# A change to a kernel

A Trainium2 kernel in raw Bass. Each change is traced through the code before it is run; then its result is given, and at the end why.

## The kernel

This version passes the check below. Parts that the changes do not touch are left out, as marked.

~~~python
from contextlib import ExitStack
import numpy as np
import concourse.bass as bass
from concourse import mybir
ALU = mybir.AluOpType
ACT = mybir.ActivationFunctionType
F32 = mybir.dt.float32
F32R = mybir.dt.float32r
I32 = mybir.dt.int32
P = 128
HEADS = 16
LN_EPS = 1e-5
MASKED = -float(2 ** 100)
RSQRT_SEED = float(0x5F3759DF)
NORM_STEPS = 16
def wait(engine, semaphore, count):
    if count > 0:
        engine.wait_ge(semaphore, count)
def shared_room(nc, ctx, shape, *names):
    tensors = []
    for name in names[:-1]:
        with nc.sbuf_tensor(name, shape, F32R) as tensor:
            tensors.append(tensor)
    return *tensors, ctx.enter_context(nc.sbuf_tensor(names[-1], shape, F32))
def exact_product(nc, out, stationary, moving, steps, first=True, last=True):
    for n in steps:
        (s_high, s_low), (m_high, m_low) = stationary(n), moving(n)
        nc.tensor.matmul(out, s_high, m_high, start=first and n == steps[0], stop=False)
        nc.tensor.matmul(out, s_high, m_low, start=False, stop=False)
        done = nc.tensor.matmul(out, s_low, m_high, start=False, stop=last and n == steps[-1])
    return done
def gated_layer(nc, x, ctxT, mask, g_xattn, wqT, bq, wkT, bk, wvT, bv, woT, bo, g_ffn, ffn_wT, mu_k, mu_r, x1, mask_bias, out):
    B, S, D = x.shape
    H = HEADS
    DH = D // H
    SCALE = float(DH) ** -0.5
    T = S // P
    K = D // P
    HG = P // DH
    N = B * H
    LAG = 3
    VALUES = 8
    PAIR = HG // 2
    RING = 5
    SIDE, QUARTERS = 32, 4
    BY_DMA = 3
    MOVES = 16 * QUARTERS * QUARTERS
    assert T == 4 and K == 4 and HG == 4 and H == 16
    MASK_ROW, MAX_ROW, ROWS = 96, 98, 100
    PT_AT = {0: 0, 1: 512, 3: 896, 2: 1024}
    PT_SETS = [[0], [1, 3], [2]]
    PT_COLS = [(0, 512), (512, 1024), (1024, 1280)]
    LATE = S - P
    with ExitStack() as ctx:
        def sb(name, shape, dt=F32):
            return ctx.enter_context(nc.sbuf_tensor(name, shape, dt))
        def psum(name):
            return ctx.enter_context(nc.psum_tensor(name, [P, 512], F32))
        def sem(name):
            return ctx.enter_context(nc.semaphore(name))
        def rooms(*names):
            return zip(*(shared_room(nc, ctx, [P, K, S], *(f"{name}_{part}" for name in names)) for part in ("high", "low")))
        w, ffn_w, mix = {}, {}, {}
        w["q"], mix["k"], _ = rooms("wq", "mix_k", "wq_room")
# ... lines 65 to 83 left out
        with nc.sbuf_tensor("kact", [P, 2, K, S], F32R) as kact_parts:
# ... lines 85 to 103 left out
        mu_rest = sb("mu_rest", [P, 2, K])
        ffn_gate = sb("ffn_gate", [P, 2])
        x_in = x_room[1]
        natural = {b: x_in if b % 2 == 0 or b == B + 1 else wo_room[0] for b in range(B + 1, 2 * B)}
        ffn_xT = {j: x_room[0] if j < BY_DMA else attn_room[j % 2] for j in range(B)}
        earlier, mixed = tiles[:, 0:2, :], tiles[:, 2:4, :]
        score_ps = [psum(f"score_ps{n}") for n in range(2)]
        prob_ps = [psum(f"prob_ps{n}") for n in range(2)]
        proj_ps = [psum(f"proj_ps{n}") for n in range(2)]
        value_ps = psum("value_ps")
        sum_ps = psum("sum_ps")
        w_loaded = {n: sem(f"w{n}_loaded") for n in "qvo"}
        w_high, w_low = ({n: sem(f"w{n}_{part}") for n in "qkvo"} for part in ("high", "low"))
        ffn_loaded = {n: sem(f"ffn_w{n}_loaded") for n in "krv"}
        ffn_high, ffn_low = sem("ffn_w_high"), {n: sem(f"ffn_w{n}_low") for n in "krv"}
        gate_loaded, gate_ready = sem("gate_loaded"), sem("gate_ready")
        mu_loaded, ffn_gate_loaded, ffn_gate_tanh, ffn_ready = sem("mu_loaded"), sem("ffn_gate_loaded"), sem("ffn_gate_tanh"), sem("ffn_ready")
        columns_loaded, bo_loaded = sem("columns_loaded"), sem("bo_loaded")
        mask_loaded, mask_scaled, mask_stored = sem("mask_loaded"), sem("mask_scaled"), sem("mask_stored")
        ident_ready = sem("ident_ready")
        pool_const, eps_set, stacks_set, bo_ready = sem("pool_const"), sem("eps_set"), sem("stacks_set"), sem("bo_ready")
        x_loaded = sem("x_loaded")
        ln_turned, ln_moved = sem("ln_turned"), [sem(f"ln_moved{a}") for a in range(QUARTERS)]
        bn_done, ln_stats, ln_step, ln_applied = sem("bn_done"), sem("ln_stats"), sem("ln_step"), sem("ln_applied")
        xt_done, xt_high, xt_low = sem("xt_done"), sem("xt_high"), sem("xt_low")
        variance_ready, variance_logged, seed_ready = sem("variance_ready"), sem("variance_logged"), sem("seed_ready")
        seed_step = sem("seed_step")
        x_first_loaded = [sem(f"x_first_loaded{m}") for m in range(T)]
        c_first_loaded = [sem(f"c_first_loaded{k}") for k in range(K)]
        wk_first_loaded = [sem(f"wk_first_loaded{k}") for k in range(K)]
        c_loaded = [sem(f"c_loaded{k}") for k in range(K)]
        c_high, c_low = sem("c_high"), sem("c_low")
        q_done, k_done, v_done, o_done = (sem(f"{n}_done") for n in "qkvo")
        q_high, k_high, q_low, k_low = sem("q_high"), sem("k_high"), sem("q_low"), sem("k_low")
        v_copied = sem("v_copied")
        q_stacked = [[sem(f"q_stacked{n}_{a}") for a in range(2)] for n in range(2)]
        k_stacked = [[sem(f"k_stacked{n}_{a}") for a in range(2)] for n in range(2)]
        scores_done, scores_read = sem("scores_done"), sem("scores_read")
        max_moved, max_high, max_split = sem("max_moved"), sem("max_high"), sem("max_split")
        max_turned, max_copied = sem("max_turned"), sem("max_copied")
        max_stacked = [[sem(f"max_stacked{n}_{a}") for a in range(2)] for n in range(2)]
        probs_done, exp_done, masked, summed = sem("probs_done"), sem("exp_done"), sem("masked"), sem("summed")
        values_done, logged, inverted = sem("values_done"), sem("logged"), sem("inverted")
        corrected, refined, normalised = sem("corrected"), sem("refined"), sem("normalised")
        attn_high, attn_low = sem("attn_high"), sem("attn_low")
        res_loaded = [sem(f"res_loaded{m}") for m in range(T)]
        res_ready, o_added = sem("res_ready"), sem("o_added")
        x1_stored = [sem(f"x1_stored{m}") for m in range(T)]
        xt_copied, zeroed, scaled = sem("xt_copied"), sem("zeroed"), sem("scaled")
        x_turned, x_moved = sem("x_turned"), sem("x_moved")
        x_mix_loaded = [sem(f"x_mix_loaded{n}") for n in range(2)]
        mixed_done, mix_high, mix_low = sem("mixed_done"), sem("mix_high"), sem("mix_low")
        fk_done, fr_done, fv_done = sem("fk_done"), sem("fr_done"), sem("fv_done")
        relu_done, square_done = sem("relu_done"), sem("square_done")
        kact_high, kact_low = sem("kact_high"), sem("kact_low")
        r_copied, r_ready, y_done, mix_added = sem("r_copied"), sem("r_ready"), sem("y_done"), sem("mix_added")
        mix_res_loaded = [sem(f"mix_res_loaded{m}") for m in range(T)]
        out_stored = [sem(f"out_stored{m}") for m in range(T)]
        def room(tensor, n):
            flat = tensor[:].rearrange("p a b -> p (a b)")[:, K * D * n:K * D * (n + 1)]
            return flat.rearrange("p (k n) -> p k n", k=K)
        c_raw = room(probs, 2)
        w_raw = {"q": room(probs, 0), "k": room(probs, 1), "v": attn_room[0][:], "o": attn_room[1][:]}
        y = room(probs, 2)[:, 0:2, :]
        ffn_raw = {"k": ffn_k_room[1], "r": ffn_r_room[1], "v": ffn_v_room}
        k_ps, r_ps, x_ps, v_ps = proj_ps, score_ps, prob_ps, (value_ps, sum_ps)
        WORK = {
            0: ("", "q1 2", ""),
            1: ("q1 3,k1 0", "k1 12", "k1 3"),
            2: ("v2 01", "v2 23", "v3 0"),
            3: ("v3 12", "v3 3,q2 0", "q2 1"),
            4: ("", "q2 2", ""),
            5: ("q2 3,k2 0", "k2 12", "k2 3"),
            6: ("o0- 01", "o0- 23", "o1- 0"),
            7: ("o1- 12", "o1- 3,q3 0", "q3 1"),
            8: ("", "q3 2", ""),
            9: ("q3 3,k3 0", "k3 12", "k3 3"),
            10: ("x0+,x1+", "o2- 01", "o2- 23,x2+"),
            11: ("x3+", "o3- 01", "o3- 23"),
            12: ("", "q0+ 01", ""),
            13: ("q0+ 23", "k0+ 01", "k0+ 23"),
            14: ("v0+ 01", "v0+ 23", "v1+ 0"),
            15: ("v1+ 12", "v1+ 3,q1+ 0", "q1+ 1"),
        }
        LAST_WORK = {
            N - 4: ("", "", ""),
            N - 3: ("", "fk0 0", "fk0 12"),
            N - 2: ("fk0 3", "fk1 01", "fk1 23"),
            N - 1: ("fk2 01", "fk2 23", "fk3 01"),
            N: ("", "fk3 23", "fr0 01"),
            N + 1: ("fr0 23", "fr1 01", "fr1 23"),
            N + 2: ("fr2 0", "fr2 12", "fr2 3"),
        }
        BANK = {"q0": 0, "k0": 1, "v0": 0, "v1": 1, "q1": 0, "k1": 1, "v2": 0, "v3": 1, "q2": 0, "k2": 1, "o0": 0, "o1": 1,
                "q3": 0, "k3": 1, "x0": 0, "x1": 2, "x2": 0, "x3": 2, "o2": 1, "o3": 1}
        BEFORE = {"q0": ("x2", 0), "v0": ("q0", 0), "q1": ("v0", 0), "v2": ("q1", 0), "q2": ("v2", 0), "o0": ("q2", 1),
                  "q3": ("o0", -1), "x0": ("q3", -1), "x2": ("x0", 0), "x3": ("x1", 0),
                  "k0": ("o3", -2), "v1": ("k0", 0), "k1": ("v1", 0), "v3": ("k1", 0), "k2": ("v3", 0), "o1": ("k2", 1),
                  "k3": ("o1", -1), "o2": ("k3", 1), "o3": ("o2", 0)}
        FIRST = {"k0": None, "x0": None}
        def bank(name):
            return (*proj_ps, value_ps)[BANK[name]]
        def o_bank(b, m):
            return bank(f"o{m}") if b < B - 1 else (*proj_ps, *score_ps)[m]
        def bank_before(name, b):
            if b == 0 and name in FIRST:
                return FIRST[name]
            while True:
                name, back = BEFORE[name]
                b += back
                if 0 <= b < B and (name[0] != "x" or b == 0):
                    return name, b
                if b < -2:
                    return None
        def k_stack_count(G):
            b, g = divmod(G, K)
            return 112 * b + (64 if g < 2 else 112)
        def value_block(b, g):
            return 0 if g < 2 else 1 + b % 2
        def x_tile(b, m):
            return tiles[:, m, :] if b <= B else natural[b][:, m, :]
        x_blocks = wo_room[1][:].rearrange("p t d -> p (t d)").rearrange("p (n m c) -> p n m c", m=T, c=SIDE)
        def x_row(b, m):
            return turning[:, :, 0:P] if (b, m) == (B - 1, 2) else x_io[:, (0, 1, 0, 2)[m], :]
        def as_row(here, b, m):
            return here.rearrange("p (n c) -> p n c", n=T) if (b, m) == (B - 1, 2) else here
        def quarter(tensor, a):
            return tensor[:].rearrange("p k n -> p (k n)")[:, K * P * a:K * P * a + K * P]
        def by_quarters(tensor, k):
            return tensor[:].rearrange("p k n -> p (k n)").rearrange("p (a k n) -> p a k n", a=QUARTERS, k=K)[:, :, k, :]
        def turned_on_tensor(b):
            return T * (0 if b == 0 else b - B + 1)
        def mix_tile(e):
            j, at = divmod(e, 2 * K)
            return j, "kr"[at // K], at % K
        SLOTS = range(N + LAG)
        block = ctx.enter_context(nc.Block())
        @block.sync
        def _(sp):
            def load_x(b):
                if b == 1:
                    sp.wait_ge(xt_done, T)
                elif 1 < b <= B:
                    sp.wait_ge(c_low, K * b)
                elif b == B + 1:
                    sp.wait_ge(q_done, K * B)
                elif b == B + 2:
                    sp.wait_ge(xt_done, turned_on_tensor(b))
                elif b == B + BY_DMA:
                    sp.wait_ge(o_done, T * B)
                elif b == B + BY_DMA + 1:
                    sp.wait_ge(xt_done, turned_on_tensor(b - 1))
                elif b > B:
                    sp.wait_ge(x_turned, T * (b - B - BY_DMA - 1))
                for m in range(T if b >= B else 0):
                    sp.wait_ge(x1_stored[m], 16 * (b - B + 1))
                if b >= B + BY_DMA:
                    for a in range(QUARTERS):
                        here = x1[b - B, P * a:P * a + P].rearrange("(m c) d -> c m d", c=SIDE)
                        sp.dma_start(natural[b][SIDE * a:SIDE * a + SIDE], here).then_inc(x_mix_loaded[b % 2], 16)
                elif b < B:
                    for a in range(QUARTERS):
                        here = x[b, P * a:P * a + P].rearrange("(m c) d -> c m d", c=SIDE)
                        sp.dma_start(tiles[SIDE * a:SIDE * a + SIDE], here).then_inc(x_loaded, 16)
                else:
                    here = x1[b - B].rearrange("(t p) d -> p t d", p=P)
                    sp.dma_start(tiles if b <= B else x_in[:], here).then_inc(x_loaded, 16)
            def move_normalised(b, a):
                sp.wait_ge(ln_turned, K * b)
                sp.wait_ge(q_done, K * b)
                sp.dma_start(quarter(x_room[1], a), tiles[SIDE * a:SIDE * a + SIDE]).then_inc(ln_moved[a], 16)
            def move_x(j):
                sp.wait_ge(x_turned, T * (j - BY_DMA + 1))
                if j < BY_DMA + 2:
                    sp.wait_ge(o_done, T * B)
                else:
                    sp.wait_ge(mixed_done, 2 * K * (j - 1))
                for a in range(QUARTERS):
                    for g in range(QUARTERS):
                        here = x_blocks[SIDE * a:SIDE * a + SIDE].rearrange("p (k g) m c -> p g k (m c)", g=QUARTERS)[:, g]
                        sp.dma_start(ffn_xT[j][SIDE * g:SIDE * g + SIDE, :, P * a:P * a + P], here).then_inc(x_moved, 16)
            def load_c(b, k):
                for a in range(QUARTERS):
                    sp.wait_ge(ln_moved[a], 16 * b)
                sp.dma_start(tiles[:, k, :], ctxT[b, P * k:P * k + P]).then_inc(c_loaded[k], 16)
            def stack_q(u):
                G, a = u // HG, u // 2 % 2
                heads, rows = slice(2 * a, 2 * a + 2), slice(2 * DH * a, 2 * DH * a + 2 * DH)
                sp.wait_ge(q_low, G + 1)
                if u >= 2 * HG:
                    sp.wait_ge(probs_done, 3 * (u + 2 - 2 * HG))
                for at, part in ((0, 0), (1, 0), (2, 1)):
                    sp.dma_start(q_stack[G % 2][DH * at:DH * at + DH, heads, :].bitcast(F32),
                                 staged_q[part][rows, :].bitcast(F32)).then_inc(q_stacked[G % 2][a], 16)
            def stack_k(u):
                G, a = u // HG, u // 2 % 2
                b, g = divmod(G, K)
                heads, rows = slice(2 * a, 2 * a + 2), slice(2 * DH * a, 2 * DH * a + 2 * DH)
                sp.wait_ge(k_low, G + 1)
                for at, part in ((0, 0), (1, 1), (2, 0)):
                    sp.dma_start(k_stack[G % 2][DH * at:DH * at + DH, heads, :].bitcast(F32),
# ... lines 305 to 311 left out
            def stack_maxima(q):
                n, a = q // 2 % 2, q % 2
                sp.wait_ge(max_copied, q + 1)
                if q >= 4:
                    sp.wait_ge(probs_done, 3 * (2 * q - 6))
                else:
                    sp.wait_ge(stacks_set, 4)
                sp.dma_start(q_stack[n][MAX_ROW:MAX_ROW + 2, 2 * a:2 * a + 2, :].bitcast(F32)
                             .rearrange("r j (t p) -> r (j t) p", p=P), max_rows[:]).then_inc(max_stacked[n][a], 16)
            def load_residual(b, m):
                if m == 2 and b < B - 1:
                    sp.wait_ge(x1_stored[0], 16 * (b + 1))
                elif m == 2:
                    for n in range(QUARTERS):
                        sp.wait_ge(ln_moved[n], 16 * (B - 1))
                elif b > 0:
                    sp.wait_ge(x1_stored[2 if m == 0 else m], 16 * b)
                elif m < 2:
                    sp.wait_ge(mask_stored, 16)
                sp.dma_start(x_row(b, m), as_row(x[b, P * m:P * m + P], b, m)).then_inc(res_loaded[m], 16)
            def store_x1(b, m):
                sp.wait_ge(o_added, T * b + m + 1)
                sp.dma_start(as_row(x1[b, P * m:P * m + P], b, m), x_row(b, m)).then_inc(x1_stored[m], 16)
            def load_ffn(name):
                if name in "kr":
                    sp.wait_ge(v_done, T * B)
                if name == "r":
                    sp.wait_ge(k_done, K * B)
                if name == "v":
                    sp.wait_ge(probs_done, 3 * N)
                sp.dma_start(ffn_raw[name][:], ffn_wT[name]).then_inc(ffn_loaded[name], 16)
            def load_mix_residual(j, m):
                if j == 0:
                    sp.wait_ge(probs_done, 3 * (N - HG))
                else:
                    sp.wait_ge(out_stored[m], 16 * j)
                sp.dma_start(res[:, m, :], x1[j, P * m:P * m + P]).then_inc(mix_res_loaded[m], 16)
            def store_out(j, m):
                sp.wait_ge(mix_added, T * j + m + 1)
                sp.dma_start(out[j, P * m:P * m + P], res[:, m, :]).then_inc(out_stored[m], 16)
# ... lines 352 to 460 left out
            def add_residual_bias(b, m):
                pool.wait_ge(res_loaded[m], 16 * (b + 1))
                nc.gpsimd.tensor_tensor(x_row(b, m), x_row(b, m), as_row(bo_gated[:], b, m), ALU.add).then_inc(res_ready, 1)
# ... lines 464 to 503 left out
            def low_part_c(b, k):
                pool.wait_ge(c_high, K * b + k + 1)
                nc.gpsimd.tensor_tensor(cT[1][:, k, :], tiles[:, k, :], cT[0][:, k, :].bitcast(F32), ALU.subtract
                                        ).then_inc(c_low, 1)
            def low_part_ffn(n, name, k):
                pool.wait_ge(ffn_high, n + 1)
                nc.gpsimd.tensor_tensor(ffn_w[name][1][:, k, :], ffn_raw[name][:, k, :], ffn_w[name][0][:, k, :].bitcast(F32),
                                        ALU.subtract).then_inc(ffn_low[name], 1)
            def low_part_act(j, g):
                pool.wait_ge(kact_high, K * j + g + 1)
                nc.gpsimd.tensor_tensor(kact[1][:, g, :], square[:, g, :], kact[0][:, g, :].bitcast(F32),
                                        ALU.subtract).then_inc(kact_low, 1)
# ... lines 516 to 579 left out
        def _(act):
            def apply_layernorm(b, m):
                act.wait_ge(ln_step, NORM_STEPS * (b + 1))
                here = there = x_tile(b, m)
                if 0 < b < B:
                    here = here.rearrange("p (k c g) -> p k c g", k=K, g=QUARTERS)
                    there = turning[:, m, 0:D].rearrange("p (k g c) -> p k c g", k=K, g=QUARTERS)
                nc.scalar.activation(there, here, ACT.Identity, bias=newton[:, 3, m:m + 1], scale=newton[:, 1, m:m + 1]
                                     ).then_inc(ln_applied, 1)
            def seed_deviations(b):
                act.wait_ge(ln_stats, T * (b + 1))
                act.wait_ge(eps_set, 1)
                nc.scalar.activation(newton[:, 1, :], moments[:, :, 1], ACT.Ln, bias=eps[:]).then_inc(variance_logged, 1)
                act.wait_ge(variance_logged, b + 1)
                nc.scalar.activation(newton[:, 1, :], newton[:, 1, :], ACT.Exp, scale=-0.5).then_inc(seed_ready, 1)
            def high_part_x(b, m):
                if b == 0:
                    act.wait_ge(xt_done, m + 1)
                    nc.scalar.copy(quarter(xT[0], m), bank(f"x{m}")[:]).then_inc(xt_high, 1)
                else:
                    act.wait_ge(ln_moved[m], 16 * b)
                    act.wait_ge(q_done, K * b)
                    nc.scalar.copy(quarter(xT[0], m), quarter(x_room[1], m)).then_inc(xt_high, 1)
            def high_part_q(b, g):
                G = K * b + g
                act.wait_ge(q_done, G + 1)
                if G > 0:
                    for a in range(2):
                        act.wait_ge(q_stacked[(G - 1) % 2][a], 48 * ((G - 1) // 2 + 1))
                nc.scalar.activation(staged_q[0][:], bank(f"q{g}")[:], ACT.Identity, bias=columns[:, 0, g:g + 1]
                                     ).then_inc(q_high, 1)
            def high_part_k(b, g):
                G = K * b + g
                act.wait_ge(k_done, G + 1)
                if G > 0:
                    for a in range(2):
                        act.wait_ge(k_stacked[(G - 1) % 2][a], k_stack_count(G - 1))
                nc.scalar.activation(staged_k[0][:], bank(f"k{g}")[:], ACT.Identity, bias=columns[:, 1, g:g + 1]
                                     ).then_inc(k_high, 1)
            def copy_v(b, m):
                act.wait_ge(v_done, T * b + m + 1)
                if b > 0:
                    act.wait_ge(values_done, K * (b - 1) + 2)
                turn = 1 + b % 2
                nc.scalar.copy(v[:, 0:turn + 1:turn, m, :], bank(f"v{m}")[:].rearrange("p (h n) -> p h n", h=2)
                               ).then_inc(v_copied, 1)
            def copy_maxima(q):
                act.wait_ge(max_turned, q + 1)
                if q > 0:
                    act.wait_ge(max_stacked[(q - 1) // 2 % 2][(q - 1) % 2], 16 * ((q - 1) // 4 + 1))
                nc.scalar.copy(max_rows[:], sum_ps[0:2 * PAIR * T, 0:P]).then_inc(max_copied, 1)
            def high_part_c(b, k):
                act.wait_ge(c_loaded[k], 16 * b)
                act.wait_ge(k_done, K * b)
                act.wait_ge(v_done, T * b)
                nc.scalar.copy(cT[0][:, k, :], tiles[:, k, :]).then_inc(c_high, 1)
            def exponent(u, c):
                act.wait_ge(probs_done, 3 * u + c + 1)
                if u >= RING:
                    act.wait_ge(values_done, (u - RING) // HG + 1)
                lo, hi = PT_COLS[c]
                nc.scalar.activation(probs[:, u % RING, lo:hi], prob_ps[(3 * u + c) % 2][:, 0:hi - lo], ACT.Exp, scale=SCALE
                                     ).then_inc(exp_done, 1)
            def log_sums(G):
                act.wait_ge(values_done, G + 1)
                if G > 0:
                    act.wait_ge(attn_low, G)
                nc.scalar.activation(inverse[:], sum_ps[:], ACT.Ln).then_inc(logged, 1)
            def invert_sums(G):
                act.wait_ge(logged, G + 1)
                nc.scalar.activation(inverse[:], inverse[:], ACT.Exp, scale=-1.0).then_inc(inverted, 1)
            def high_part_attn(G):
                b, g = divmod(G, K)
                act.wait_ge(normalised, G + 1)
                if g == 0 and b > 0:
                    act.wait_ge(o_done, T * b)
                nc.scalar.activation(attn[0][:, g, :], inverse[:], ACT.Identity, bias=columns[:, 2, g:g + 1]
                                     ).then_inc(attn_high, 1)
            def split_first_c(k):
                act.wait_ge(c_first_loaded[k], 16)
                nc.scalar.copy(cT[0][:, k, :], c_raw[:, k, :]).then_inc(c_high, 1)
            def split_weights(name, k):
                if name == "k":
                    act.wait_ge(wk_first_loaded[k], 16)
                else:
                    act.wait_ge(w_loaded[name], 16)
                nc.scalar.copy(w[name][0][:, k, :], w_raw[name][:, k, :]).then_inc(w_high[name], 1)
            def split_ffn(name):
                act.wait_ge(ffn_loaded[name], 16)
                nc.scalar.copy(ffn_w[name][0][:], ffn_raw[name][:]).then_inc(ffn_high, 1)
            def copy_x(j, m):
                act.wait_ge(xt_done, turned_on_tensor(B + j) + m + 1)
                if j == 0:
                    act.wait_ge(q_done, K * B)
                else:
                    act.wait_ge(mixed_done, 2 * K * j)
                here = bank(f"x{m}") if j == 0 else x_ps[m % 2]
                nc.scalar.copy(ffn_xT[j][:, :, P * m:P * m + P], here[:].rearrange("p (k n) -> p k n", k=K)
                               ).then_inc(xt_copied, 1)
            def scale_earlier(e):
                j, n, k = mix_tile(e)
                if j < BY_DMA:
                    act.wait_ge(xt_copied, T * (j + 1))
                else:
                    act.wait_ge(x_moved, MOVES * (j - BY_DMA + 1))
                act.wait_ge(zeroed, 1)
                act.wait_ge(ffn_ready, 1)
                wait(act, mixed_done, e - 1)
                col = "kr".index(n)
                nc.scalar.activation(earlier[:, e % 2, 1:S], ffn_xT[j][:, k, 0:S - 1], ACT.Identity, scale=mu_rest[:, col, k:k + 1]
                                     ).then_inc(scaled, 1)
            def high_part_mix(e):
                j, n, k = mix_tile(e)
                act.wait_ge(mixed_done, e + 1)
                if j == 0:
                    act.wait_ge({"k": q_done, "r": k_done}[n], K * B)
                else:
                    act.wait_ge({"k": fk_done, "r": fr_done}[n], K * j)
                nc.scalar.copy(mix[n][0][:, k, :], mixed[:, e % 2, :]).then_inc(mix_high, 1)
            def relu_k(j, g):
                act.wait_ge(fk_done, K * j + g + 1)
                if j == 0:
                    for a in range(2):
                        act.wait_ge(q_stacked[1][a], 48 * (N // HG // 2))
                        act.wait_ge(k_stacked[1][a], k_stack_count(N // HG - 1))
                else:
                    act.wait_ge(kact_low, K * (j - 1) + g + 1)
                nc.scalar.activation(square[:, g, :], k_ps[g % 2][:], ACT.Relu).then_inc(relu_done, 1)
            def high_part_act(j, g):
                act.wait_ge(square_done, K * j + g + 1)
                if j == 0:
                    act.wait_ge(values_done, N // HG)
                else:
                    act.wait_ge(fv_done, T * j)
                nc.scalar.copy(kact[0][:, g, :], square[:, g, :]).then_inc(kact_high, 1)
            def copy_r(m):
                act.wait_ge(fr_done, m + 1)
                act.wait_ge(probs_done, 3 * (N - HG))
                nc.scalar.copy(r_tanh[:, m, :], r_ps[m % 2][:]).then_inc(r_copied, 1)
            def gate_r(j, m):
                act.wait_ge(fr_done, T * j + m + 1)
                act.wait_ge(y_done, T * (j - 1) + m + 1)
                nc.scalar.activation(r_tanh[:, m, :], r_ps[m % 2][:], ACT.Tanh, scale=0.5).then_inc(r_ready, 1)
            def first(i, b, s):
                if 0 <= b < B and s == 12:
                    high_part_attn(K * b)
                if 2 <= i <= N and i % 2 == 0:
                    copy_maxima(i // 2 - 1)
            def second(i, b, s):
                now, has_next = 0 <= b < B, -1 <= b < B - 1
                if now and s in (1, 5, 9):
                    high_part_q(b, {1: 1, 5: 2, 9: 3}[s])
                if has_next and s == 13:
                    high_part_q(b + 1, 0)
                if has_next and b >= 0 and s == 10:
                    high_part_x(b + 1, 0)
                if has_next and b >= 0 and s == 11:
                    high_part_x(b + 1, 3)
                if now and s == 5:
                    seed_deviations(b + 1)
                if i == N + 2:
                    seed_deviations(B + 1)
                if now and s in (6, 7):
                    apply_layernorm(b + 1, 2 * (s - 6))
                if i == N - 6:
                    copy_x(0, 0)
                if i == N - 5:
                    copy_x(0, 3)
                if i in (N - 3, N - 2, N - 1):
                    scale_earlier({N - 3: 3, N - 2: 5, N - 1: 7}[i])
                if i == N - 1:
                    relu_k(0, 1)
                if i == N + 2:
                    copy_r(1)
# ... lines 754 to 867 left out
            def mix_k(j):
                e = 2 * K * j
                scale_earlier(e)
                scale_earlier(e + 1)
                high_part_mix(e)
                scale_earlier(e + 2)
                high_part_mix(e + 1)
                scale_earlier(e + 3)
                high_part_mix(e + 2)
                high_part_mix(e + 3)
# ... lines 878 to 953 left out
        def _(dve):
            def layernorm_stats(b, m):
                if b == 0:
                    dve.wait_ge(x_first_loaded[m], 16)
                elif b < B:
                    dve.wait_ge(x_loaded, 16 * QUARTERS * b)
                elif b < B + BY_DMA:
                    dve.wait_ge(x_loaded, 16 * QUARTERS * (B - 1) + 16 * (b - B + 1))
                else:
# ... lines 963 to 965 left out
            def turn_x(j, m):
                dve.wait_ge(ln_applied, T * (B + j) + m + 1)
                if j == BY_DMA:
                    dve.wait_ge(o_done, T * B)
                else:
                    dve.wait_ge(x_moved, MOVES * (j - BY_DMA))
                nc.vector.transpose(out=x_blocks[:, :, m, :], in_=natural[B + j][:, m, :].rearrange("p (n c) -> p n c", c=SIDE)
                                    ).then_inc(x_turned, 1)
            def aggregate_stats(b):
                dve.wait_ge(bn_done, T * (b + 1))
                if b > 0:
                    dve.wait_ge(ln_step, NORM_STEPS * b)
                for m in range(T):
                    nc.vector.bn_aggr(moments[:, m, :], stats[:, m, :]).then_inc(ln_stats, 1)
            def low_part_x(b, m):
                dve.wait_ge(xt_high, T * b + m + 1)
                here = bank(f"x{m}")[:] if b == 0 else quarter(x_room[1], m)
                nc.vector.tensor_tensor(quarter(xT[1], m), here, quarter(xT[0], m).bitcast(F32), ALU.subtract).then_inc(xt_low, 1)
            def turn_normalised(b, k):
                dve.wait_ge(ln_applied, T * (b + 1))
                wait(dve, ln_turned, K * b - 1 - k)
                nc.vector.transpose(out=tiles[:, :, P * k:P * k + P].rearrange("p g (m c) -> p m g c", c=SIDE),
                                    in_=turning[:, :, P * k:P * k + P].rearrange("p m (g c) -> p m g c", c=SIDE)
                                    ).then_inc(ln_turned, 1)
            def low_part_q(b, g):
                dve.wait_ge(q_high, K * b + g + 1)
                nc.vector.scalar_tensor_tensor(out=staged_q[1][:], in0=bank(f"q{g}")[:], scalar=columns[:, 0, g:g + 1],
                                               in1=staged_q[0][:].bitcast(F32), op0=ALU.add, op1=ALU.subtract
                                               ).then_inc(q_low, 1)
            def low_part_k(b, g):
                dve.wait_ge(k_high, K * b + g + 1)
                nc.vector.scalar_tensor_tensor(out=staged_k[1][:], in0=bank(f"k{g}")[:], scalar=columns[:, 1, g:g + 1],
                                               in1=staged_k[0][:].bitcast(F32), op0=ALU.add, op1=ALU.subtract
                                               ).then_inc(k_low, 1)
            def maximum(u, t):
                c = max(t - 1, 0)
                if t != 1:
                    dve.wait_ge(scores_done, 3 * u + c + 1)
                at = P if t == 1 else 0
                here = score_ps[(3 * u + c) % 2][:, at:at + P * (t + 1)]
                nc.vector.tensor_tensor_reduce(out=here, in0=here, in1=causal[:, LATE - P * t:S], scale=-1.0, scalar=3e38,
                                               op0=ALU.add, op1=ALU.min, accum_out=least[:, u // 2 % 2, T * (u % 2) + t:T * (u % 2) + t + 1]
                                               ).then_inc(scores_read, 1)
# ... lines 1009 to 1019 left out
            def correct(G):
                dve.wait_ge(inverted, G + 1)
                nc.vector.tensor_tensor(sum_ps[:], sum_ps[:], inverse[:], ALU.mult).then_inc(corrected, 1)
            def refine(G):
                dve.wait_ge(corrected, G + 1)
                nc.vector.scalar_tensor_tensor(out=inverse[:], in0=sum_ps[:], scalar=-2.0, in1=inverse[:], op0=ALU.add,
                                               op1=ALU.mult).then_inc(refined, 1)
            def normalise(G):
                dve.wait_ge(refined, G + 1)
                nc.vector.scalar_tensor_tensor(out=inverse[:], in0=value_ps[:], scalar=-1.0, in1=inverse[:], op0=ALU.mult,
                                               op1=ALU.mult).then_inc(normalised, 1)
            def low_part_attn(G):
                g = G % K
                dve.wait_ge(attn_high, G + 1)
                nc.vector.scalar_tensor_tensor(out=attn[1][:, g, :], in0=inverse[:], scalar=columns[:, 2, g:g + 1],
                                               in1=attn[0][:, g, :].bitcast(F32), op0=ALU.add, op1=ALU.subtract
                                               ).then_inc(attn_low, 1)
            def add_output(b, m):
                dve.wait_ge(o_done, T * b + m + 1)
                dve.wait_ge(res_ready, T * b + (1, 2, 4, 3)[m])
                nc.vector.scalar_tensor_tensor(out=x_row(b, m), in0=as_row(o_bank(b, m)[:], b, m), scalar=gate[:, 0:1],
                                               in1=x_row(b, m), op0=ALU.mult, op1=ALU.add).then_inc(o_added, 1)
            def split_weights(name, k):
                dve.wait_ge(w_high[name], k + 1)
                nc.vector.tensor_tensor(w[name][1][:, k, :], w_raw[name][:, k, :], w[name][0][:, k, :].bitcast(F32),
                                        ALU.subtract).then_inc(w_low[name], 1)
            def normalise_first(m):
                dve.wait_ge(ln_step, NORM_STEPS)
                nc.vector.tensor_scalar(tiles[:, m, :], tiles[:, m, :], newton[:, 1, m:m + 1], newton[:, 3, m:m + 1], ALU.mult,
                                        ALU.add).then_inc(ln_applied, 1)
            def low_part_first_c(k):
                dve.wait_ge(c_high, k + 1)
                nc.vector.tensor_tensor(cT[1][:, k, :], c_raw[:, k, :], cT[0][:, k, :].bitcast(F32), ALU.subtract).then_inc(c_low, 1)
            def low_part_ffn(n, name):
                dve.wait_ge(ffn_high, n + 1)
                nc.vector.tensor_tensor(ffn_w[name][1][:], ffn_raw[name][:], ffn_w[name][0][:].bitcast(F32),
                                        ALU.subtract).then_inc(ffn_low[name], 1)
            def mix_tokens(e):
                j, n, k = mix_tile(e)
                dve.wait_ge(scaled, e + 1)
                dve.wait_ge(mu_loaded, 16 * 2)
                wait(dve, mix_low, e - 1)
                col = "kr".index(n)
                nc.vector.scalar_tensor_tensor(out=mixed[:, e % 2, :], in0=ffn_xT[j][:, k, :], scalar=mu[:, col, k:k + 1],
                                               in1=earlier[:, e % 2, :], op0=ALU.mult, op1=ALU.add).then_inc(mixed_done, 1)
            def low_part_mix(e):
                j, n, k = mix_tile(e)
                dve.wait_ge(mix_high, e + 1)
                nc.vector.tensor_tensor(mix[n][1][:, k, :], mixed[:, e % 2, :], mix[n][0][:, k, :].bitcast(F32),
                                        ALU.subtract).then_inc(mix_low, 1)
            def square_k(j, g):
                dve.wait_ge(relu_done, K * j + g + 1)
                nc.vector.tensor_tensor(square[:, g, :], square[:, g, :], square[:, g, :], ALU.mult).then_inc(square_done, 1)
            def gate_values(j, m):
                dve.wait_ge(fv_done, T * j + m + 1)
                dve.wait_ge(r_ready, T * j + m + 1)
                wait(dve, mix_added, T * j + m - 1)
                nc.vector.scalar_tensor_tensor(out=y[:, m % 2, :], in0=r_tanh[:, m, :], scalar=1.0, in1=v_ps[m % 2][:],
                                               op0=ALU.add, op1=ALU.mult).then_inc(y_done, 1)
            def add_values(j, m):
                dve.wait_ge(y_done, T * j + m + 1)
                dve.wait_ge(ffn_ready, 2)
                dve.wait_ge(mix_res_loaded[m], 16 * (j + 1))
                nc.vector.scalar_tensor_tensor(out=res[:, m, :], in0=y[:, m % 2, :], scalar=ffn_gate[:, 0:1], in1=res[:, m, :],
                                               op0=ALU.mult, op1=ALU.add).then_inc(mix_added, 1)
            def combine(j, m):
                gate_values(j, m)
                add_values(j, m)
# ... lines 1088 to 1235 left out
            def take_stats(b):
                for m in range(T):
                    layernorm_stats(b, m)
                aggregate_stats(b)
# ... lines 1240 to 1317 left out
        def _(pe):
# ... lines 1319 to 1336 left out
            def turn_maxima(q):
                pe.wait_ge(max_split, q + 1)
                ended = (2 * q + 1 - VALUES) // HG + 1
                if ended > 0:
                    pe.wait_ge(refined, ended)
                nc.tensor.matmul(sum_ps[0:2 * PAIR * T, 0:P], split_max[:], ident_parts[:], start=True, stop=True
                                 ).then_inc(max_turned, 1)
            def probabilities(u, c):
                G, j = divmod(u, HG)
                n = G % 2
                if c == 0 and u % 2 == 0:
                    pe.wait_ge(max_stacked[n][j // 2], 16 * (G // 2 + 1))
                if 3 * u + c >= 2:
                    pe.wait_ge(exp_done, 3 * u + c - 1)
                here = prob_ps[(3 * u + c) % 2]
                at = 0
                for k in PT_SETS[c]:
                    width = S - P * k
                    last = nc.tensor.matmul(here[:, at:at + width], k_stack[n][0:ROWS, j, P * k:P * k + P],
                                            q_stack[n][0:ROWS, j, P * k:S], start=True, stop=True)
                    at += width
                last.then_inc(probs_done, 1)
            def values(G):
                b, g = divmod(G, K)
                pe.wait_ge(summed, 3 * HG * (G + 1))
                pe.wait_ge(v_copied, T * (b + 1))
                if G > 0:
                    pe.wait_ge(normalised, G)
                if g == 1 and b + 1 == B:
                    pe.wait_ge(xt_copied, T)
                for k in range(T):
                    for j in range(HG):
                        at = P * (g % 2) + DH * j
                        nc.tensor.matmul(value_ps[DH * j:DH * j + DH, P * k:S], v[:, value_block(b, g), k, at:at + DH],
                                         probs[:, (HG * G + j) % RING, PT_AT[k]:PT_AT[k] + S - P * k],
                                         start=(k == 0), stop=(k == T - 1), skip_group_check=True)
                pe.wait_ge(max_copied, min(2 * G + 4, N // 2))
                for j in range(HG):
                    nc.tensor.matmul(sum_ps[DH * j:DH * j + DH, 0:P], ones[:], probs[:, (HG * G + j) % RING, 0:P],
                                     start=True, stop=True, skip_group_check=True)
                for j in range(HG):
                    last = nc.tensor.matmul(sum_ps[DH * j:DH * j + DH, P:S], ones[:], prob_sum[:, (HG * G + j) % RING, :],
                                            start=True, stop=True, skip_group_check=True)
                last.then_inc(values_done, 1)
            def free_bank(name, b):
                before = bank_before(name, b)
                if before:
                    (kind, n), b = before[0], before[1]
                    pe.wait_ge({"q": q_low, "k": k_low, "v": v_copied, "o": o_added, "x": xt_low}[kind], T * b + int(n) + 1)
            def project_q(b, g, k):
                if k == 0:
                    free_bank(f"q{g}", b)
                if k == 0 and g == 0:
                    pe.wait_ge(xt_low, T * (b + 1))
                if b == 0 and g == 0:
                    pe.wait_ge(w_low["q"], k + 1)
                last = exact_product(nc, bank(f"q{g}")[:], lambda k: [part[:, k, P * g:P * g + P] for part in w["q"]],
                                     lambda k: [by_quarters(part, k) for part in xT], [k], k == 0, k == K - 1)
                if k == K - 1:
                    last.then_inc(q_done, 1)
            def project_k(b, g, k):
                if k == 0:
                    free_bank(f"k{g}", b)
                if g == 0:
                    pe.wait_ge(c_low, K * b + k + 1)
                if b == 0 and g == 0:
                    pe.wait_ge(w_low["k"], k + 1)
                last = exact_product(nc, bank(f"k{g}")[:], lambda k: [part[:, k, P * g:P * g + P] for part in w["k"]],
                                     lambda k: [part[:, k, :] for part in cT], [k], k == 0, k == K - 1)
                if k == K - 1:
                    last.then_inc(k_done, 1)
            def project_v(b, m, k):
                if k == 0:
                    free_bank(f"v{m}", b)
                if k == 0 and m == 0:
                    pe.wait_ge(c_low, K * (b + 1))
                if b == 0 and m == 0:
                    pe.wait_ge(w_low["v"], k + 1)
                last = exact_product(nc, bank(f"v{m}")[:], lambda k: [part[:, k, P * m:P * m + P] for part in cT],
                                     lambda k: [part[:, k, :] for part in w["v"]], [k], k == 0, k == K - 1)
                if k == K - 1:
                    last.then_inc(v_done, 1)
            def project_o(b, m, k):
                if k == 0 and b < B - 1:
                    free_bank(f"o{m}", b)
                elif k == 0 and m < 2:
                    pe.wait_ge(relu_done, 3 + m)
                elif k == 0:
                    pe.wait_ge(r_copied, 1 + m)
                if m == 0:
                    pe.wait_ge(attn_low, K * b + k + 1)
                    pe.wait_ge(w_low["o"], K)
                last = exact_product(nc, o_bank(b, m)[:], lambda k: [part[:, k, P * m:P * m + P] for part in attn],
                                     lambda k: [part[:, k, :] for part in w["o"]], [k], k == 0, k == K - 1)
                if k == K - 1:
                    last.then_inc(o_done, 1)
            def transpose_x(b, m):
                if b == B and m > 1:
                    pe.wait_ge(xt_copied, m - 1)
                elif b == B + 1 and m < 2:
                    pe.wait_ge(exp_done, 3 * N)
                elif b > B:
                    pe.wait_ge(xt_copied, T * (b - B) + m - 1)
                elif m != 1:
                    free_bank(f"x{m}", b)
                elif b > 0:
                    pe.wait_ge(normalised, K * (b - 1) + 1)
                pe.wait_ge(ln_applied, T * b + m + 1)
                here = bank(f"x{m}") if b <= B else x_ps[m % 2]
                for k in range(K):
                    last = nc.tensor.transpose(here[:, P * k:P * k + P], x_tile(b, m)[:, P * k:P * k + P], ident[:])
                last.then_inc(xt_done, 1)
            def project_fk(j, g, k):
                if g == 0:
                    pe.wait_ge(mix_low, 2 * K * j + k + 1)
                    pe.wait_ge(ffn_low["k"], 1)
                if k == 0 and j == 0 and g < 2:
                    if g == 0:
                        pe.wait_ge(xt_copied, 3)
                    else:
                        pe.wait_ge(o_added, T * (B - 1))
                elif k == 0 and j == 1 and g < 2:
                    pe.wait_ge(o_added, T * (B - 1) + 1 + g)
                elif k == 0:
                    pe.wait_ge(relu_done, K * j + g - 1)
                last = exact_product(nc, k_ps[g % 2][:], lambda k: [part[:, k, P * g:P * g + P] for part in ffn_w["k"]],
                                     lambda k: [part[:, k, :] for part in mix["k"]], [k], k == 0, k == K - 1)
                if k == K - 1:
                    last.then_inc(fk_done, 1)
            def project_fr(j, m, k):
                if m == 0:
                    pe.wait_ge(mix_low, 2 * K * j + K + k + 1)
                    pe.wait_ge(ffn_low["r"], k + 1)
                if k == 0 and j == 0 and m < 2:
                    pe.wait_ge(scores_read, T * N)
                elif k == 0 and j == 0:
                    pe.wait_ge(r_copied, m - 1)
                elif k == 0 and j == 1 and m < 2:
                    pe.wait_ge(o_added, T * (B - 1) + 3 + m)
                elif k == 0:
                    pe.wait_ge(r_ready, T * j + m - 1)
                last = exact_product(nc, r_ps[m % 2][:], lambda k: [part[:, k, P * m:P * m + P] for part in mix["r"]],
                                     lambda k: [part[:, k, :] for part in ffn_w["r"]], [k], k == 0, k == K - 1)
                if k == K - 1:
                    last.then_inc(fr_done, 1)
            def project_fv(j, m, k):
                if m == 0:
                    pe.wait_ge(kact_low, K * j + k + 1)
                    pe.wait_ge(ffn_low["v"], 1)
                if k == 0 and j == 0 and m < 2:
                    pe.wait_ge(normalised, N // HG)
                elif k == 0:
                    pe.wait_ge(y_done, T * j + m - 1)
                last = exact_product(nc, v_ps[m % 2][:], lambda k: [part[:, k, P * m:P * m + P] for part in kact],
                                     lambda k: [part[:, k, :] for part in ffn_w["v"]], [k], k == 0, k == K - 1)
                if k == K - 1:
                    last.then_inc(fv_done, 1)
            project = {"q": project_q, "k": project_k, "v": project_v, "o": project_o}
            project_mix = {"k": project_fk, "r": project_fr}
            def work(b, s, part):
                for piece in WORK[s][part].split(","):
                    if not piece:
                        continue
                    name, *steps = piece.split()
                    of = b + {"+": 1, "-": -1}.get(name[2:], 0)
                    if of == B and name[0] == "x":
                        transpose_x(of, int(name[1]))
                    if not 0 <= of < B:
                        continue
                    for k in (steps[0] if steps else ""):
                        project[name[0]](of, int(name[1]), int(k))
            def last_work(i, part):
                for piece in LAST_WORK[i][part].split(","):
                    if piece:
                        name, steps = piece.split()
                        for k in steps:
                            project_mix[name[1]](0, int(name[2]), int(k))
            def share(i, b, s, part):
                if i in LAST_WORK:
                    last_work(i, part)
                else:
                    work(b, s, part)
            def slot(i):
                b, s = divmod(i, H)
                u = i - LAG
                now, then = 0 <= i < N, 0 <= u < N
                if now:
                    scores(i, 0)
                if then:
                    probabilities(u, 0)
                if 2 <= i <= N and i % HG == 0:
                    turn_maxima(i // 2 - 1)
                if i % HG == 0 and 0 <= i - VALUES < N:
                    values((i - VALUES) // HG)
                share(i, b, s, 0)
                if 2 <= i <= N and i % HG == 2:
# ... lines 1533 to 1590 left out
def build(nc, x, ctxT, mask, g_xattn, g_ffn, wqT, bq, wkT, bk, wvT, bv, woT, bo, w_rT, w_kT, w_vT, mu_r, mu_k, out):
    x1 = nc.dram_tensor("x1", list(x.shape), F32, kind="Internal").ap()
    mask_bias = nc.dram_tensor("mask_bias", list(mask.shape), F32, kind="Internal").ap()
    ffn_wT = {"k": w_kT, "r": w_rT, "v": w_vT}
    gated_layer(nc, x, ctxT, mask, g_xattn, wqT, bq, wkT, bk, wvT, bv, woT, bo, g_ffn, ffn_wT, mu_k, mu_r, x1, mask_bias, out)
def lay_out(inputs):
    a = {n: np.asarray(v) for n, v in inputs.items()}
    D = a["x"].shape[-1]
    K, DH = D // P, D // HEADS
    def tiles(w):
        return np.ascontiguousarray(w.T.reshape(K, P, -1).transpose(1, 0, 2))
    def heads_by_pairs(v):
        return v.reshape(2 * K, 2, DH, -1).swapaxes(1, 2).reshape(D, -1)
    def columns(v):
        return np.ascontiguousarray(v.reshape(K, P).T)
    return {
        "x": np.ascontiguousarray(a["x"]),
        "ctxT": np.ascontiguousarray(a["ctx_1024"].transpose(0, 2, 1)),
# ... lines 1609 to 1625 left out
def kernel(**inputs):
# ... lines 1627 to 1630 left out
    args = {n: nc.dram_tensor(f"in_{n}", v.shape, mybir.dt.from_np(v.dtype), kind="ExternalInput").ap()
            for n, v in arrays.items()}
    out = nc.dram_tensor("out_x", arrays["x"].shape, F32, kind="ExternalOutput").ap()
    build(nc, **args, out=out)
    run = run_bass_kernel_spmd(nc, [{f"in_{n}": v for n, v in arrays.items()}], core_ids=[0])
    return run.results[0]["out_x"]
~~~

## The check

Each version is built for the chip and then run in the instruction-level simulator with its race detector on. The run must end, and the outputs must be finite and agree with the reference within bounds. A version can fail by a data race, a semaphore race, a deadlock, NaN or inf, wrong values, a read of memory that it has not written, or a refusal by the build. The simulator fills memory that was never written with NaN and refuses most reads of bytes that still belong to an earlier tile.

## Change 1, to the kernel above

~~~diff
--- before.py
+++ after.py
@@ -178,8 +178,8 @@
             7: ("o1- 12", "o1- 3,q3 0", "q3 1"),
             8: ("", "q3 2", ""),
             9: ("q3 3,k3 0", "k3 12", "k3 3"),
-            10: ("x0+,x1+", "o2- 01", "o2- 23,x2+"),
-            11: ("x3+", "o3- 01", "o3- 23"),
+            10: ("x0+,x1+,o2- 0", "o2- 12", "o2- 3,x2+"),
+            11: ("x3+,o3- 0", "o3- 12", "o3- 3"),
             12: ("", "q0+ 01", ""),
             13: ("q0+ 23", "k0+ 01", "k0+ 23"),
             14: ("v0+ 01", "v0+ 23", "v1+ 0"),
@@ -195,11 +195,11 @@
             N + 2: ("fr2 0", "fr2 12", "fr2 3"),
         }
         BANK = {"q0": 0, "k0": 1, "v0": 0, "v1": 1, "q1": 0, "k1": 1, "v2": 0, "v3": 1, "q2": 0, "k2": 1, "o0": 0, "o1": 1,
-                "q3": 0, "k3": 1, "x0": 0, "x1": 2, "x2": 0, "x3": 2, "o2": 1, "o3": 1}
+                "q3": 0, "k3": 1, "x0": 0, "x1": 2, "x2": 0, "x3": 2, "o2": 0, "o3": 1}
         BEFORE = {"q0": ("x2", 0), "v0": ("q0", 0), "q1": ("v0", 0), "v2": ("q1", 0), "q2": ("v2", 0), "o0": ("q2", 1),
-                  "q3": ("o0", -1), "x0": ("q3", -1), "x2": ("x0", 0), "x3": ("x1", 0),
+                  "q3": ("o0", -1), "o2": ("q3", 1), "x0": ("o2", -2), "x2": ("x0", 0), "x3": ("x1", 0),
                   "k0": ("o3", -2), "v1": ("k0", 0), "k1": ("v1", 0), "v3": ("k1", 0), "k2": ("v3", 0), "o1": ("k2", 1),
-                  "k3": ("o1", -1), "o2": ("k3", 1), "o3": ("o2", 0)}
+                  "k3": ("o1", -1), "o3": ("k3", 1)}
         FIRST = {"k0": None, "x0": None}
         def bank(name):
             return (*proj_ps, value_ps)[BANK[name]]
~~~

### Trace

1. Hunks.
 - `WORK[10]`, `WORK[11]`: the PE pieces of `o2-` and `o3-` are spread over all three parts of a slot (0 | 12 | 3 instead of 01 | 23). In each row the x transposes of part 0 still come first.
 - `BANK`: `o2` moves from 1 (`proj_ps[1]`) to 0 (`proj_ps[0]`).
 - `BEFORE`: `o2` now follows `("q3", 1)`, `x0` follows `("o2", -2)` instead of `("q3", -1)`, and `o3` follows `("k3", 1)`. Semaphores reached through `free_bank`: `q_low`, `k_low`, `o_added`.

2. The k steps. `o2- 0`, `12`, `3` still give k = 0,1,2,3 in order, so `start` falls on k = 0 and `stop` with `o_done` on k = 3. The same holds for `o3-`. The attention waits sit under `if m == 0`, so o2 and o3 have none to lose. `o_done` keeps its order o0, o1, o2, o3.

3. Bank 0 in a first trip. `q0(0)`: `BEFORE["q0"]` is `("x2", 0)` and b = 0, so it waits `xt_low >= 3`. `x0(0)` is in `FIRST` and returns None. `q0(1)`: x2 and x0 are skipped because their b is 1; then `("o2", -2)` gives b = -1, out of range but not below -2, so the walk goes on to `q3` with b = 0: `q_low >= 4`. That is the real previous user, since no o2 exists yet.

4. Bank 0 in a middle trip, b = 2. `q0(2)` is issued at slot 12 of b = 1. It walks x2(2), x0(2), then o2(0): `o_added >= 3`. o2(0) is issued at slot 10 of b = 1, two slots earlier on PE, so its producer precedes the wait. o2(0) itself waits q3(1): `q_low >= 8`, and q3(1) ended at slot 9. `add_output(0, 2)` needs `o_done >= 3` and `res_ready >= 4`, neither behind q0. The middle closes.

5. Bank 1. o3(0) now waits k3(1): `k_low >= 8`; k3(1) ends at slot 9 and o3 starts at slot 11. `k0(2)` waits o3(0): `o_added >= 4`. Since o2 has left the bank, dropping its link loses no needed order. Closed by `"k3": ("o1", -1), "o3": ("k3", 1)`.

6. The last batch, b = B-1, slot 10, so i = N-6. `LAST_WORK` starts at N-4, so `WORK[10]` is used. Part 0 is `"x0+,x1+,o2- 0"`. For `x0+`, `of` = B, and `if of == B and name[0] == "x"` calls `transpose_x(B, 0)`. Which branch? `b == B and m > 1` is false for m = 0; `b == B + 1` and `b > B` are false; `elif m != 1` is true, so `free_bank("x0", B)` runs.

7. What does it wait for? In `bank_before("x0", B)` the name is in `FIRST` but b is not 0. `BEFORE["x0"]` gives `o2`, b = B-2. With B at least 2, `0 <= b < B` holds and the name is not an x, so the pair is returned. `free_bank` then emits `pe.wait_ge(o_added, T*(B-2) + 3)`. B is not printed as a number, but `natural` and the `j >= BY_DMA` branches provide for batches beyond the third, so several batches are meant. For B = 8 the wait is `o_added >= 27`.

8. Can that count arrive? `o_added` is raised by `add_output`, whose m = 2 instance for b = 6 waits `o_done >= 27`. By then o0(6) and o1(6) have been issued at slots 6 to 8 of b = 7, so `o_done` reaches 26. The 27th comes from o2(6) at k = 3, which is `o2- 3` in part 2 of this same slot 10, after `x0+`. PE starts matmuls in program order as the Trainium skill states; its only reordering pulls weight loads ahead, and a wait on the PE stream holds what follows. So o2(6) stands behind a wait that needs o2(6).

9. Could another path raise the count? `add_output(b, m)` in the printed code is the only increment of `o_added`, and `project_o` the only one of `o_done`. The DVE parts that call `add_output` are left out, but each call still waits on `o_done`. The old `("q3", -1)` gave `q_low >= 4B`, already issued at slot 9; that wait has been exchanged for one in the future.

10. Remaining place: o2(B-2) would follow x0(B) in bank 0 while waiting only `q_low >= 4B`, not `xt_copied`. It could overwrite x0 before `copy_x(0, 0)` reads it. PE never gets that far, so this conflict stays behind the stop.

11. Ranking: the wait in step 7 is a self-cycle on PE, certain on every schedule, and is met before the step 10 conflict. Earlier batches trace clean. The forecast is a deadlock at slot N-6, with PE waiting on `o_added` for an o2 that it has not yet issued.

Verdict before the run: it deadlocks (chance of passing: 3 in 100).

### Result

The version deadlocked.

~~~text
DeadlockException: Deadlock detected!
simulate(): machine quiescent with 12 timeline(s) still parked — deadlock:
  Core 0: PE waits for DVE, DVE waits for PE.
  Core 0: PE is stuck at I-29094 (EventSemaphore, just before kernel.py:1447): o_added (Sem214) is 58 and must be >= 59. DVE I-17601 (TensorScalarPtr, kernel.py:1040) would add 1, but comes 5 instructions after I-17596, where DVE is stuck; 5 more instructions would add to it.
  Core 0: DVE is stuck at I-17596 (CustomDveAnt, kernel.py:1006): scores_done (Sem186) is 751 and must be >= 752. PE I-29114 (Matmult, kernel.py:1334) would add 1, but comes 16 instructions after I-29094, where PE is stuck; 16 more instructions would add to it.
  Core 0: PL is stuck at I-6362 (TensorScalarAffineSelect, kernel.py:444): exp_done (Sem198) is 741 and must be >= 743. ACT I-11492 (Activation, kernel.py:641) would add 1, but
~~~

## Trying a fix

Step 8 found it: `o_added` is 58 and must be 59, so `B` is 16, and `x0+` waits for the later o2(14). A repair must also remove step 10's conflict in bank 0; the `xt_copied` 3 wait of `project_fk`, taken alone, would then miss o2(14) in bank 0.

~~~diff
--- before.py
+++ after.py
@@ -179,5 +179,5 @@
             8: ("", "q3 2", ""),
             9: ("q3 3,k3 0", "k3 12", "k3 3"),
-            10: ("x0+,x1+,o2- 0", "o2- 12", "o2- 3,x2+"),
+            10: ("x0+,o2- 0", "x1+,o2- 12", "o2- 3,x2+"),
             11: ("x3+,o3- 0", "o3- 12", "o3- 3"),
             12: ("", "q0+ 01", ""),
@@ -204,4 +204,6 @@
         def bank(name):
             return (*proj_ps, value_ps)[BANK[name]]
+        def last_x_bank(m):
+            return proj_ps[1] if m == 1 else value_ps
         def o_bank(b, m):
             return bank(f"o{m}") if b < B - 1 else (*proj_ps, *score_ps)[m]
@@ -674,5 +676,5 @@
                 else:
                     act.wait_ge(mixed_done, 2 * K * j)
-                here = bank(f"x{m}") if j == 0 else x_ps[m % 2]
+                here = last_x_bank(m) if j == 0 else x_ps[m % 2]
                 nc.scalar.copy(ffn_xT[j][:, :, P * m:P * m + P], here[:].rearrange("p (k n) -> p k n", k=K)
                                ).then_inc(xt_copied, 1)
@@ -1433,15 +1435,17 @@
             def transpose_x(b, m):
                 if b == B and m > 1:
-                    pe.wait_ge(xt_copied, m - 1)
+                    pe.wait_ge(xt_copied, 2 * m - 3)
+                elif b == B and m == 1:
+                    pe.wait_ge(k_low, K * B)
                 elif b == B + 1 and m < 2:
                     pe.wait_ge(exp_done, 3 * N)
                 elif b > B:
                     pe.wait_ge(xt_copied, T * (b - B) + m - 1)
-                elif m != 1:
+                elif b == 0 and m != 1:
                     free_bank(f"x{m}", b)
                 elif b > 0:
                     pe.wait_ge(normalised, K * (b - 1) + 1)
                 pe.wait_ge(ln_applied, T * b + m + 1)
-                here = bank(f"x{m}") if b <= B else x_ps[m % 2]
+                here = bank(f"x{m}") if b < B else last_x_bank(m) if b == B else x_ps[m % 2]
                 for k in range(K):
                     last = nc.tensor.transpose(here[:, P * k:P * k + P], x_tile(b, m)[:, P * k:P * k + P], ident[:])
@@ -1453,5 +1457,5 @@
                 if k == 0 and j == 0 and g < 2:
                     if g == 0:
-                        pe.wait_ge(xt_copied, 3)
+                        pe.wait_ge(o_added, T * (B - 1) - 1)
                     else:
                         pe.wait_ge(o_added, T * (B - 1))
~~~

The last x tiles leave bank 0: x0, x2 and x3 take `value_ps` behind `normalised`, then copies 1 and 3; x1 takes bank 1 behind `k_low` 64. x3's wait also covers x1's copy before o3 reuses bank 1. `project_fk` waits `o_added` 59 for o2(14). The main risk is the left-out place of `copy_x(0, 1)` and `copy_x(0, 2)` on ACT: x1 comes one part later, and x3 needs the third copy. Both likely fit slot N-6. Chance of passing: 86 in 100.

The patched version passed the check.

The run bears out the wait cycle, and the race detector accepts the new banks; no hunk was tested alone, and nothing ran on a chip. The patch cures the fault. It gives up placing `x1+` in part 0, and x3 now waits for three copies, not two. The try's "would then miss o2(14)" is true only of the `xt_copied` 3 wait taken alone, and of this patch because it also moves x2 out of bank 0; an x2 kept there would itself have needed the wait for o2(14). "Both likely fit slot N-6" was a guess at left-out lines.

## Why change 1 failed

A wait holds the instructions after it in its engine's stream, so the work that raises its count must not stand behind it. The rule comes from the code and the message. Before the change `x0+` for batch B went through `("q3", -1)`, hence `q_low >= 64`, whose q matmuls PE has all issued by slot 9. A chip would hang too (not run).

The trace in hindsight. The forecast was right, by the real cause; steps 7 and 8 decided it. The example wait of 27 for B = 8 becomes 59 for B = 16.

Step 8 is false in "issued at slots 6 to 8": `o1- 3` stands in `WORK[7]`, so o0 and o1 finish issuing in slots 6 and 7. The conclusion is untouched.

Step 9 left the DVE calls open. The message puts the `add_output` that would raise `o_added` to 59 five instructions after a `maximum` that waits for `scores_done` 752. The matmul for that count also stands behind PE's wait, so the increment depends on PE twice: through these scores and through `o_done` of o2(14).

Step 10's conflict of o2 with x0 in bank 0 was never reached. The step missed a second one behind the same stop: x2(B) would follow o2(14) in bank 0 while waiting only `xt_copied` 1, not `o_added` 59. The patched version lacks both, since `last_x_bank` keeps every x tile of batch B out of `proj_ps[0]`.

To carry over. When a PSUM bank's order table is edited, evaluate the derived wait at the boundary batch too, and check that nothing its count needs, directly or through another engine, stands behind the wait in the waiting engine's stream.
